# A change to a kernel

A Trainium2 kernel in raw Bass. Each change is traced through the code before it is run; then its result is given, and at the end why.

## The inputs

From the reference program:

~~~python
kernel_name = 'mk_xattn_ffn_d1_seqx_r8_4426e5'
~~~

The reference program's inputs, by name, type and shape:

~~~text
x: float32 [64, 128, 128]
ctx_1024: float32 [64, 120, 128]
mask_BxS2_bf0: bool [64, 120]
L0_xattn_Wq: float32 [128, 128]
L0_xattn_bq: float32 [128]
L0_xattn_Wk: float32 [128, 128]
L0_xattn_bk: float32 [128]
L0_xattn_Wv: float32 [128, 128]
L0_xattn_bv: float32 [128]
L0_xattn_Wo: float32 [128, 128]
L0_xattn_bo: float32 [128]
L0_ffn_Wr: float32 [8, 128]
L0_ffn_W1: float32 [8, 128, 512]
L0_ffn_b1: float32 [8, 512]
L0_ffn_W2: float32 [8, 512, 128]
L0_ffn_b2: float32 [8, 128]
~~~

## The kernel

This version passes the check below. Parts that the changes do not touch are left out, as marked.

~~~python
from contextlib import ExitStack
import concourse.bass as bass
from concourse import mybir
F32 = mybir.dt.float32
F32R = mybir.dt.float32r
U32 = mybir.dt.uint32
I32 = mybir.dt.int32
BF16 = mybir.dt.bfloat16
ALU = mybir.AluOpType
ACT = mybir.ActivationFunctionType
AX = mybir.AxisListType
P = 128
MASKED = -float(2**100)
EPS = 1e-5
# ... lines 15 to 24 left out
def moe_attention(nc, x, ctx, mask, maskT, Wq, Wk, bqk, Wv, bv, Wo, bo, Wr, W1, b12, W2, out):
    S, B, D = x.shape
    KL = ctx.shape[2]
    E, _, HID = W1.shape
    H, DH = 16, 8
    G, J = 4, 4
    R = 32
    NHI, NLO, MSK = 3, 7, 11
    NCH = B // 2
# ... lines 34 to 38 left out
    REGION = NTOK + TB
    SPARE = E * REGION
# ... lines 41 to 47 stand in the diff
    K2 = 2 * KL
    NK = N2 + K2
    NP = 6
    ND = 4
    NC = 3
    with ExitStack() as st:
        sb = lambda name, shape, dt=F32: st.enter_context(nc.sbuf_tensor(name, shape, dt))
        sem = lambda name: st.enter_context(nc.semaphore(name))
        two = lambda name: [sem(f"{name}{k}") for k in range(2)]
        four = lambda name: [sem(f"{name}{k}") for k in range(4)]
        xres = sb("xres", [P, B, D])
        x2s = sb("x2s", [P, N2])
        xn = [sb(f"xn{k}", [P, 2, D]) for k in range(2)]
        rows = [sb(f"rows{k}", [P, 2, 2, ROW]) for k in range(4)]
# ... lines 62 to 64 left out
        dense = [sb(f"dense{k}", [P, G, NK], F32R) for k in range(ND)]
# ... lines 66 to 71 left out
        mx = [sb(f"mx{k}", [P, J, G, 2]) for k in range(2)]
# ... lines 73 to 75 left out
        on = sb("on", [P, H, DH])
# ... lines 77 to 87 left out
        ident = sb("ident", [P, P])
        wrT = sb("wrT", [P, E])
        stats = sb("stats", [P, 4, 6])
        mv = sb("mv", [P, 4, 2])
# ... lines 92 to 100 stand in the diff
        tsum = sb("tsum", [P, 2])
        tinv = sb("tinv", [P, 2])
        tidx = sb("tidx", [P, 2, 8], U32)
        pick = sb("pick", [P, 4])
        hot = sb("hot", [P, 2, 2, E], BF16)
        taken = sb("taken", [P, 2, E], BF16)
        taken2 = sb("taken2", [P, E], BF16)
        before = sb("before", [P, E], BF16)
# ... lines 109 to 111 left out
        eidx = sb("eidx", [P, E])
# ... lines 113 to 117 left out
        idf = sb("idf", [P, 4])
# ... lines 119 to 142 left out
        wsp = sb("wsp", [P, 2, 2, HID], F32R)
        hid = sb("hid", [P, 2, HID])
# ... lines 145 to 160 left out
        bank = [st.enter_context(nc.psum_tensor(f"bank{k}", [P, 512], F32)) for k in range(8)]
# ... lines 162 to 164 left out
        narrow = bank[5]
        small = bank[6:8]
        ysum = (bank[5], bank[7])
        rl_at, pos_at = slice(S, S + 2 * E), slice(S + 2 * E, S + 4 * E)
        w_in, w_in2, wqk_in, bias_in = (sem(k) for k in ("w_in", "w_in2", "wqk_in", "bias_in"))
        dense_set, kb_zero, qb_zero, pad_set = sem("dense_set"), sem("kb_zero"), sem("qb_zero"), sem("pad_set")
        x_in, ctx_in = four("x_in"), [sem(f"ctx_in{k}") for k in range(NC)]
# ... lines 172 to 190 stand in the diff
        zrow_done, spare_done, b_in = sem("zrow_done"), sem("spare_done"), sem("b_in")
        wraw_in, wsplit, wsave = two("wraw_in"), sem("wsplit"), two("wsave")
        cnt_full, tables, tails, tail_done, early_full, led = (
            sem(k) for k in ("cnt_full", "tables", "tails", "tail_done", "early_full", "led"))
        x_tile, w1_tile, w2_tile, b_tile, y_out = four("x_tile"), four("w1_tile"), four("w2_tile"), four("b_tile"), four("y_out")
        xt_full, xt_hi, xt_lo, id_done = (sem(k) for k in ("xt_full", "xt_hi", "xt_lo", "id_done"))
        h_full, h_hi, h_val, h_lo = sem("h_full"), sem("h_hi"), sem("h_val"), sem("h_lo")
        yt_full, yt_taken, yr_full, yr_taken = sem("yt_full"), sem("yt_taken"), sem("yr_full"), sem("yr_taken")
        y_in, fin_a, fin_b = [sem(f"y_in{k}") for k in range(4)], sem("fin_a"), sem("fin_b")
# ... lines 200 to 204 left out
        SLOTS = range(-4, NCH + 4)
        XGROUPS = [(0, 1), (1, 2), (2, 4)] + [(a, a + 4) for a in range(4, NCH, 4)]
        XGROUP = {c: i for i, (a, b) in enumerate(XGROUPS) for c in range(a, b)}
        WUNITS = {2 * u: u for u in range(2 * E)}
        def chunk(c):
            return 0 <= c < NCH
# ... lines 211 to 229 left out
        def _(sp):
            def load_x(i):
                a, b = XGROUPS[i]
# ... lines 233 to 239 stand in the diff
                else:
                    sp.wait_ge(b_full, 8 * (c - ND + 1))
                sp.wait_ge(hi_done, 2 * c + 1)
# ... lines 243 to 248 stand in the diff
                sp.dma_start(d[1::4, :, :].bitcast(F32), comp[:, NK:2 * NK].bitcast(F32)).then_inc(dn_in[c % 2], 16)
            def key_blocks(c):
                if c < 2:
                    sp.wait_ge(kb_zero, c + 1)
                else:
                    sp.wait_ge(w_full, 8 * (c - 1))
# ... lines 255 to 263 stand in the diff
                if c < 2:
                    sp.wait_ge(qb_zero, c + 1)
                else:
                    sp.wait_ge(b_full, 8 * (c - 1))
                for j in range(J):
                    sp.dma_start(qb[c % 2][R * j:R * j + R, j, :, :].bitcast(F32),
                                 dense[c % ND][R * j:R * j + R, :, 0:N2].bitcast(F32)).then_inc(qblk[c % 2], 16)
            def maxima(c):
                sp.wait_ge(nm_split, 2 * c + 2)
                sp.wait_ge(qblk[c % 2], 64 * (c // 2 + 1))
                for half, row in ((0, NHI), (1, NLO)):
                    sp.dma_start(qb[c % 2][row:row + 1].rearrange("a j g (b q) -> a (j g b) q", b=2).bitcast(F32),
                                 negm[c % 2][:, half, :].bitcast(F32)).then_inc(mrow[c % 2], 16)
# ... lines 277 to 286 left out
            sp.dma_start(bob[:, :], bo.rearrange("(a n) -> a n", a=1).to_broadcast([P, D])).then_inc(w_in2, 16)
            sp.wait_ge(mask_f, 1)
            sp.dma_start(maskd.bitcast(F32), maskf[:, :].bitcast(F32)).then_inc(mask_dram, 16)
# ... lines 290 to 299 stand in the diff
                if n == -2:
                    sp.dma_start(wrT[:, :], Wr).then_inc(w_in, 16)
# ... lines 302 to 311 left out
                if n + 1 in WUNITS:
                    u = WUNITS[n + 1]
                    if u >= 2:
# ... lines 315 to 330 stand in the diff
                sp.wait_ge(wsave[w], 16 * E)
            sp.wait_ge(b_in, 16)
# ... lines 333 to 341 left out
            def step(t, n):
# ... lines 343 to 350 left out
                def routed_to(last):
                    for k in range(4):
                        sp.wait_ge(scat[k], 64 * ((last - k) // 4 + 1))
                if n == -1:
# ... lines 355 to 361 stand in the diff
                    second(start[1])
                    routed_to(NCH - 3)
                    load_rows(start[1])
                    sp.wait_ge(b_full, 8 * NCH)
# ... lines 366 to 417 left out
        def _(pool):
# ... lines 419 to 424 left out
            def pads(k):
                g.tensor_copy(dense[k][:, :, 0:N2], ident[:, MSK:MSK + 1].rearrange("p (g a) -> p g a", g=1).to_broadcast([P, G, N2])).then_inc(dense_set, 1)
                g.tensor_copy(dense[k][:, :, N2:NK], ones_k[:, :].rearrange("p (g a) -> p g a", g=1).to_broadcast([P, G, K2])).then_inc(dense_set, 1)
# ... lines 428 to 450 left out
            def add_bias(c):
                pool.wait_ge(lnx_done, c + 1)
                for b in range(2):
                    xb = xres[:, 2 * c + b:2 * c + b + 1, :]
                    last = g.tensor_tensor(xb, xb, bob[:, :].rearrange("p (a d) -> p a d", a=1), ALU.add)
                last.then_inc(xbo_done, 1)
            def scatter(r, parts):
                if 0 in parts:
                    pool.wait_ge(pos_done, r + 1)
                for bk in parts:
                    g.indirect_dma_start(xd, bass.IndirectOffsetOnAxis(ap=posi[r % 4][:, bk:bk + 1], axis=0),
                                         rows[r % 4][:, bk // 2, bk % 2, :], None,
                                         bounds_check=SPARE - 1, oob_is_err=False).then_inc(scat[r % 4], 16)
# ... lines 464 to 516 stand in the diff
                f = t + d
# ... lines 518 to 521 left out
                g.tensor_copy(idt[f.phase][:, :], xrow[f.phase][:, :, D:D + 1].bitcast(I32).rearrange("p n a -> p (n a)")).then_inc(id_done, 1)
# ... lines 523 to 537 left out
        def _(dve):
# ... lines 539 to 549 left out
            def normalise(w):
                src = small[0][:, :].rearrange("p (h r) -> p h r", h=H)
                dve.wait_ge(ott_full, w + 1)
                v.reciprocal(rden[:].rearrange("p g j -> p (g j)"), src[:, :, DH]).then_inc(rc_done, 1)
                dve.wait_ge(rc_done, w + 1)
                dve.wait_ge(ont_full, w)
                v.tensor_tensor(on[:], src[:, :, 0:DH],
                                rden[:].rearrange("p g (j a) -> p (g j) a", a=1).to_broadcast([P, H, DH]),
                                ALU.mult).then_inc(on_done, 1)
            def residual(w):
                dve.wait_ge(wo_full, w + 1)
                dve.wait_ge(xbo_done, w // 2 + 1)
                xb = xres[:, w:w + 1, :].rearrange("p a d -> p (a d)")
                v.tensor_tensor(xb, small[1][:, 0:D], xb, ALU.add).then_inc(x1_done, 1)
            def low(c):
                dve.wait_ge(hi_done, 2 * c + 2)
                for i, (at, to) in enumerate(((slice(0, N2), 0), (slice(N2, NK), NK + N2))):
                    hi = comp[:, NK:NK + N2] if i == 0 else comp[:, N2:NK]
                    v.scalar_tensor_tensor(comp[:, to:to + at.stop - at.start], narrow[:, at], bias_qk[:, i:i + 1], hi,
                                           ALU.add, ALU.subtract).then_inc(lo_done, 1)
            def best(c, u):
                if not chunk(c):
                    return
                b, gg = divmod(u, G)
                m = 8 * c + u
                dve.wait_ge(w_full, m + 1)
                if u == 0:
                    dve.wait_ge(nm_full, max(c - 1, 0))
                v.tensor_reduce(mx[c % 2][:, :, gg, b], wide[m % 2][:, 0:J * KL].rearrange("p (j k) -> p j k", j=J),
# ... lines 579 to 585 stand in the diff
            def todo(n):
                out = []
                if chunk(n + 4):
                    out += [(b, xres[:, 2 * (n + 4) + b:2 * (n + 4) + b + 1, :]) for b in range(2)]
                if chunk(n - 2):
                    out += [(2 + b, xres[:, 2 * (n - 2) + b:2 * (n - 2) + b + 1, :]) for b in range(2)]
                return out
            def moments(n):
# ... lines 594 to 596 left out
                if chunk(n + 4):
                    k = XGROUP[n + 4]
# ... lines 599 to 604 stand in the diff
            def gather(n):
                i = n + 4
                if not todo(n):
# ... lines 608 to 667 stand in the diff
                if k == 0:
                    dve.wait_ge(pos_full, r + 1)
                    v.tensor_tensor(place[:], narrow[:, pos_at].rearrange("p (b e) -> p b e", b=2),
                                    region[:].rearrange("p (a e) -> p a e", a=1).to_broadcast([P, 2, E]), ALU.add).then_inc(pos_taken, 1)
                    if r == NCH - EARLY:
                        dve.wait_ge(early_full, 1)
                    v.tensor_tensor(before[:, :], before[:, :], taken2[:, :], ALU.add).then_inc(pos_chain, 1)
                elif k == 1:
                    dve.wait_ge(pos_taken, r + 1)
                    for b in range(2):
                        last = v.tensor_tensor(placed[:, 2 * b:2 * b + 2, :], hot[:, b, :, :],
# ... lines 679 to 688 left out
            def choose(r):
                dve.wait_ge(rl_full, r + 1)
                lg = narrow[:, rl_at].rearrange("p (b e) -> p b e", b=2)
                for b in range(2):
                    last = v.max(top[:, b, :], lg[:, b, :])
                last.then_inc(top_max, 1)
                dve.wait_ge(top_max, r + 1)
                for b in range(2):
                    last = v.max_index(tidx[:, b, :], top[:, b, :], lg[:, b, :])
                last.then_inc(rl_taken, 1)
                v.tensor_tensor(topd[:], top[:], top[:, :, 0:1].to_broadcast([P, 2, E]), ALU.subtract).then_inc(top_sub, 1)
            def early_lead():
# ... lines 701 to 706 left out
                v.scalar_tensor_tensor(tab_r[:, 0:HEAD], lead[:, 0:1].to_broadcast([1, HEAD]), float(REGION), lead_ofs[:, :],
                                       ALU.mult, ALU.add).then_inc(led, 1)
                link(v.tensor_scalar(lead_at[:, 0:E], eidx[0:1, :], lead[:, 0:1], None, ALU.is_equal))
                put(v.tensor_scalar(lead_row[:, :], lead_at[:, 0:1], float(HEAD * TB), None, ALU.mult))
# ... lines 711 to 755 stand in the diff
            put(v.memset(mv[:], 1.0))
# ... lines 757 to 771 left out
            def output_bias():
                dve.wait_ge(w_in2, 32)
                dve.wait_ge(bo_done, 1)
                v.tensor_tensor(bob[:, :], heads[:, 0:D], bob[:, :], ALU.add).then_inc(bo_done, 1)
# ... lines 776 to 841 left out
        def _(act):
# ... lines 843 to 849 left out
            def exponential(c, t):
                if not chunk(c):
                    return
                i = 8 * c + t
                act.wait_ge(b_full, i + 1)
                if i >= NP:
                    act.wait_ge(pv_done, (i - NP) // 4 + 1)
                if i == 0:
                    act.wait_ge(mcol_done, 1)
                a.activation(pt[i % NP][:].rearrange("p j q -> p (j q)"), scores[t % 2][0:KL, :], ACT.Exp,
                             bias=mcol[:, 2 * c + t // G:2 * c + t // G + 1], scale=SCALE).then_inc(exp_done, 1)
# ... lines 861 to 879 left out
            def take_heads(w):
                act.wait_ge(pv_done, w + 1)
                if w >= 2:
                    act.wait_ge(ott_full, w - 1)
                a.activation(ots[w % 2][:].rearrange("p g q -> p (g q)"), heads[:, :], ACT.Copy).then_inc(ot_taken, 1)
            def take_on(w):
                act.wait_ge(ont_full, w + 1)
                if w:
                    act.wait_ge(wo_full, w)
# ... lines 889 to 895 stand in the diff
                    last = a.activation(xn[f % 2][:, b, :], xres[:, 2 * f + b, :], ACT.Identity,
                                        bias=shift[:, b:b + 1], scale=ys[1][:, b:b + 1])
# ... lines 898 to 904 stand in the diff
                    last = a.activation(rows[r % 4][:, b, 0, 0:D], xres[:, 2 * r + b, :], ACT.Identity,
                                        bias=shift[:, 2 + b:3 + b], scale=ys[1][:, 2 + b:3 + b])
                last.then_inc(ln2_done, 1)
# ... lines 908 to 946 stand in the diff
                if after(n, d, 2):
                    act.wait_ge(h_full, f.count(HC, -HC))
                a.activation(xTh[f.parity], bank[4][:, :], ACT.Copy).then_inc(xt_hi, 1)
# ... lines 950 to 976 left out
        def _(pe):
            t_ = nc.tensor
            pe.wait_ge(ident_done, 2)
            def output_bias():
                pe.wait_ge(w_in, 2 * 16)
# ... lines 982 to 991 stand in the diff
            def project(c):
                pe.wait_ge(hx_done, c + 1)
                if c == 0:
# ... lines 995 to 1004 stand in the diff
                pe.wait_ge(ctx_in[p % NC], 16 * (p // NC + 1))
                t_.matmul(narrow[:, 0:N2], wraw[:, 0, :], xT[c % 2][:, :], start=True, stop=True)
# ... lines 1007 to 1049 stand in the diff
                    pe.wait_ge(w_free, m - 1)
                t_.matmul(wide[m % 2][:, 0:J * KL].rearrange("p (j k) -> p j k", j=J), dense[c % ND][:, g, b * S:(b + 1) * S],
                          kb[c % 2][:, :, g, b * KL:(b + 1) * KL], start=True, stop=True).then_inc(w_full, 1)
            def by_key(c, t):
# ... lines 1054 to 1063 left out
            def weigh(w):
                c, b = divmod(w, 2)
                pe.wait_ge(exp_done, 4 * w + 4)
                if w == 0:
                    pe.wait_ge(bo_done, 2)
                else:
                    pe.wait_ge(ot_taken, w)
                if b == 0:
                    pe.wait_ge(v_taken, c + 1)
                for g in range(G):
                    for j in range(J):
                        last = t_.matmul(heads[R * j:R * j + R, g * S:(g + 1) * S], vs[c % 2][:, b, G * g + j, :],
                                         pt[(4 * w + g) % NP][:, j, :], start=True, stop=True, tile_position=(0, R * j))
# ... lines 1077 to 1099 stand in the diff
                    last = t_.matmul(narrow[:, rl_at.start + b * E:rl_at.start + (b + 1) * E], x2s[:, b * S:(b + 1) * S],
# ... lines 1101 to 1110 stand in the diff
                    last = t_.matmul(dst, ones[:, :], before[:, :], start=False, stop=b == 0)
                    if b:
                        last = t_.matmul(dst, ones[:, :], taken[:, 0, :], start=False, stop=True)
# ... lines 1114 to 1168 stand in the diff
                pe.wait_ge(x_tile[f.phase], f.turns(16))
                if not (n == -1 and d == 1):
                    pe.wait_ge(xt_lo, f.count(1))
# ... lines 1172 to 1176 left out
            pe.wait_ge(pos_chain, 3 * NCH - 2)
            pe.wait_ge(x2t_taken, NCH)
# ... lines 1179 to 1220 left out
def laid_out(inputs):
    import numpy as np
    a = {name: np.asarray(value) for name, value in inputs.items()}
    E, HID, D = a['L0_ffn_W2'].shape
# ... lines 1225 to 1239 left out
def kernel(**inputs):
# ... lines 1241 to 1250 left out
    B, S, D = inputs["x"].shape
# ... lines 1252 to 1255 left out
~~~

## The check

Each version is built for the chip and then run in the instruction-level simulator with its race detector on. The run must end, and the outputs must be finite and agree with the reference within bounds. A version can fail by a data race, a semaphore race, a deadlock, NaN or inf, wrong values, a read of memory that it has not written, or a refusal by the build. The simulator fills memory that was never written with NaN and refuses most reads of bytes that still belong to an earlier tile.

## Change 1, to the kernel above

~~~diff
--- before.py
+++ after.py
@@ -41,7 +41,7 @@
     ROW = D + 4
     NOWHERE = 1 << 20
     HEAD = 3
-    EARLY = 3
+    EARLY = 4
     NQ = B // TN
     SCALE = float(DH) ** -0.5
     N2 = 2 * S
@@ -92,9 +92,9 @@
         ve = sb("ve", [P, 4])
         minus_half = sb("minus_half", [P, 4])
         ys = [sb(f"y{k}", [P, 4]) for k in range(2)]
-        yy = sb("yy", [P, 4])
+        yy = [sb(f"yy{k}", [P, 4]) for k in range(3)]
+        neg = sb("neg", [P, 4])
         shift = sb("shift", [P, 4])
-        vyy = sb("vyy", [P, 4])
         top = sb("top", [P, 2, 8])
         topd = sb("topd", [P, 2, 8])
         tope = sb("tope", [P, 2, 8])
@@ -172,19 +172,20 @@
         mask_in, mask_f, mask_dram, mcol_done = sem("mask_in"), sem("mask_f"), sem("mask_dram"), sem("mcol_done")
         mask_row = two("mask_row")
         ident_done, bo_done, half_done, vs_zero = sem("ident_done"), sem("bo_done"), sem("half_done"), sem("vs_zero")
-        st_done, ag_done, ve_done, root_done, nt_done, lnx_done, ln2_done, dve_chain = (
-            sem(k) for k in ("st_done", "ag_done", "ve_done", "root_done", "nt_done", "lnx_done", "ln2_done", "dve_chain"))
+        st_done, ag_done, ln_chain, nt_done, lnx_done, ln2_done, dve_chain = (
+            sem(k) for k in ("st_done", "ag_done", "ln_chain", "nt_done", "lnx_done", "ln2_done", "dve_chain"))
         tx_full, hx_done, pj_full, hi_done, lo_done, xbo_done = (
             sem(k) for k in ("tx_full", "hx_done", "pj_full", "hi_done", "lo_done", "xbo_done"))
         w_full, w_free = sem("w_full"), sem("w_free")
-        dn_in, qblk, kblk, mrow = two("dn_in"), two("qblk"), two("kblk"), two("mrow")
+        dn_in, qblk, kblk, kfirst, mrow = two("dn_in"), two("qblk"), two("kblk"), two("kfirst"), two("mrow")
         v_full, v_taken = sem("v_full"), sem("v_taken")
         nm_full, nm_split = sem("nm_full"), sem("nm_split")
         b_full, exp_done, pv_done = sem("b_full"), sem("exp_done"), sem("pv_done")
         ot_taken, ott_full, rc_done, on_done = sem("ot_taken"), sem("ott_full"), sem("rc_done"), sem("on_done")
         ont_full, ont_taken, wo_full, x1_done = sem("ont_full"), sem("ont_taken"), sem("wo_full"), sem("x1_done")
         x2t_full, x2t_taken, rl_full, rl_taken = sem("x2t_full"), sem("x2t_taken"), sem("rl_full"), sem("rl_taken")
-        top_max, top_sub, top_exp, top_chain, routed = (sem(k) for k in ("top_max", "top_sub", "top_exp", "top_chain", "routed"))
+        top_max, top_sub, top_exp, pick_chain, share_chain, routed = (
+            sem(k) for k in ("top_max", "top_sub", "top_exp", "pick_chain", "share_chain", "routed"))
         pos_full, pos_taken, pos_chain, pos_done, kept = (
             sem(k) for k in ("pos_full", "pos_taken", "pos_chain", "pos_done", "kept"))
         scat, rows2 = four("scat"), sem("rows2")
@@ -233,7 +234,7 @@
                 sp.dma_start(xres[:, 2 * a:2 * b, :], x[:, 2 * a:2 * b, :]).then_inc(x_in[i % 4], 16)
             def load_ctx(p):
                 sp.dma_start(ctxr[p % NC][:, :, :], ctx[:, 4 * p:4 * p + 4, :].rearrange("d (c b) k -> d c (b k)", c=2)).then_inc(ctx_in[p % NC], 16)
-            def spread(c):
+            def spread_high(c):
                 d = dense[c % ND][:]
                 if c < ND:
                     sp.wait_ge(dense_set, 2 * (c + 1))
@@ -243,6 +244,8 @@
                 sp.dma_start(d[2::4, :, 0:N2].bitcast(F32), comp[:, NK:NK + N2].bitcast(F32)).then_inc(dn_in[c % 2], 16)
                 sp.wait_ge(hi_done, 2 * c + 2)
                 sp.dma_start(d[2::4, :, N2:NK].bitcast(F32), comp[:, N2:NK].bitcast(F32)).then_inc(dn_in[c % 2], 16)
+            def spread_low(c):
+                d = dense[c % ND][:]
                 sp.wait_ge(lo_done, 2 * c + 1)
                 sp.dma_start(d[0::4, :, :].bitcast(F32), comp[:, 0:NK].bitcast(F32)).then_inc(dn_in[c % 2], 16)
                 sp.wait_ge(lo_done, 2 * c + 2)
@@ -255,9 +258,11 @@
                 sp.wait_ge(dn_in[c % 2], 64 * (c // 2 + 1))
                 for j in range(J):
                     sp.dma_start(kb[c % 2][R * j:R * j + R, j, :, :].bitcast(F32),
-                                 dense[c % ND][R * j:R * j + R, :, N2:NK].bitcast(F32)).then_inc(kblk[c % 2], 16)
+                                 dense[c % ND][R * j:R * j + R, :, N2:NK].bitcast(F32)).then_inc((kblk if j else kfirst)[c % 2], 16)
             def mask_rows(c):
-                sp.wait_ge(kblk[c % 2], 64 * (c // 2 + 1))
+                if c == 0:
+                    sp.wait_ge(mask_dram, 16)
+                sp.wait_ge(kfirst[c % 2], 16 * (c // 2 + 1))
                 sp.dma_start(kb[c % 2][MSK:MSK + 1].rearrange("a j g n -> a (j g) n").bitcast(F32),
                              maskd.bitcast(F32)[2 * c:2 * c + 2, :].rearrange("(a g b) k -> a g (b k)", a=1, g=1).to_broadcast([1, G * J, K2])).then_inc(mask_row[c % 2], 16)
             def query_blocks(c):
@@ -290,10 +295,6 @@
             def slot(n):
                 if chunk(n + 1):
                     query_blocks(n + 1)
-                if n == -2:
-                    sp.wait_ge(mask_dram, 16)
-                if chunk(n + 2):
-                    mask_rows(n + 2)
                 if n == -3:
                     load_x(3)
                     load_ctx(1)
@@ -315,16 +316,19 @@
                         sp.wait_ge(wsplit, 2 * u - 2)
                     sp.dma_start(hid[:, u % 2, :], (W1, W2)[u % 2][u // 2]).then_inc(wraw_in[u % 2], 16)
                 if chunk(n + 3):
-                    spread(n + 3)
+                    spread_high(n + 3)
+                if chunk(n + 1):
+                    maxima(n + 1)
+                if chunk(n + 3):
+                    spread_low(n + 3)
                 if n - 1 in WUNITS:
                     u = WUNITS[n - 1]
                     sp.wait_ge(wsplit, 2 * u + 2)
                     sp.dma_start(wd[u // 2].rearrange("p (k w n) -> p k w n", k=2, w=2)[:, :, u % 2, :].bitcast(F32),
                                  wsp[:, :, u % 2, :].bitcast(F32)).then_inc(wsave[u % 2], 16)
-                if chunk(n + 1):
-                    maxima(n + 1)
                 if chunk(n + 3):
                     key_blocks(n + 3)
+                    mask_rows(n + 3)
             for n in SLOTS:
                 slot(n)
             for w in range(2):
@@ -355,7 +359,7 @@
                     start = [t + d for d in range(1, 5)]
                     sp.wait_ge(led, 1)
                     first(start[0])
-                    routed_to(NCH - 1 - EARLY)
+                    routed_to(NCH - 4)
                     load_rows(start[0])
                     second(start[0])
                     first(start[1])
@@ -464,53 +468,67 @@
             def root(n):
                 i = n + 4
                 pool.wait_ge(ag_done, i + 1)
-                if i:
-                    pool.wait_ge(nt_done, 4 * i)
-                g.tensor_scalar(ve[:, :], mv[:, :, 1], 1.0, EPS, ALU.mult, ALU.add).then_inc(ve_done, 1)
-                pool.wait_ge(ve_done, i + 1)
-                g.tensor_tensor(ys[0][:, :], ve[:, :], minus_half[:, :], ALU.pow).then_inc(root_done, 1)
+                g.tensor_scalar(ve[:, :], mv[:, :, 1], 1.0, EPS, ALU.mult, ALU.add).then_inc(ln_chain, 1)
+                pool.wait_ge(ln_chain, 6 * i + 1)
+                g.tensor_tensor(ys[0][:, :], ve[:, :], minus_half[:, :], ALU.pow).then_inc(ln_chain, 1)
+                pool.wait_ge(ln_chain, 6 * i + 2)
+                g.tensor_tensor(yy[0][:, :], ve[:, :], ys[0][:, :], ALU.mult).then_inc(ln_chain, 1)
+                pool.wait_ge(ln_chain, 6 * i + 3)
+                g.tensor_tensor(yy[1][:, :], yy[0][:, :], ys[0][:, :], ALU.mult).then_inc(ln_chain, 1)
+                pool.wait_ge(ln_chain, 6 * i + 4)
+                g.tensor_scalar(yy[2][:, :], yy[1][:, :], 0.5, -1.5, ALU.mult, ALU.add).then_inc(ln_chain, 1)
+                pool.wait_ge(ln_chain, 6 * i + 5)
+                g.tensor_tensor(neg[:, :], yy[2][:, :], ys[0][:, :], ALU.mult).then_inc(ln_chain, 1)
+                pool.wait_ge(ln_chain, 6 * i + 6)
+                if chunk(n + 3):
+                    pool.wait_ge(lnx_done, n + 4)
+                if chunk(n - 3):
+                    pool.wait_ge(ln2_done, n - 2)
+                g.tensor_scalar(ys[1][:, :], neg[:, :], -1.0, 0.0, ALU.mult, ALU.add)
+                g.tensor_tensor(shift[:, :], mv[:, :, 0], neg[:, :], ALU.mult).then_inc(nt_done, 1)
             pool.wait_ge(half_done, 1)
             pool.wait_ge(pad_set, 1)
             pads(0)
+            def copy_rows(r):
+                pool.wait_ge(ln2_done, r + 1)
+                rw = rows[r % 4]
+                g.tensor_scalar(rw[:, :, 1, 0:D], rw[:, :, 0, 0:D], 1.0, 0.0, ALU.mult, ALU.add).then_inc(rows2, 1)
+                g.tensor_scalar(rw[:, :, :, D:D + 1].bitcast(I32).rearrange("p b k a -> p (b k a)"), idf[:, :], 1.0, 0.0, ALU.mult, ALU.add).then_inc(rows2, 1)
+                pool.wait_ge(rows2, 3 * r + 2)
+                g.tensor_scalar(idf[:, :], idf[:, :], 1.0, 4.0, ALU.mult, ALU.add).then_inc(rows2, 1)
+                pool.wait_ge(rows2, 3 * r + 3)
+            def split_weights(u):
+                e, w = divmod(u, 2)
+                pool.wait_ge(wraw_in[w], 16 * (e + 1))
+                if e >= 1:
+                    pool.wait_ge(wsave[w], 16 * e)
+                g.tensor_scalar(wsp[:, 0, w, :], hid[:, w, :], 1.0, 0.0, ALU.mult, ALU.add).then_inc(wsplit, 1)
+                pool.wait_ge(wsplit, 2 * u + 1)
+                g.tensor_tensor(wsp[:, 1, w, :], hid[:, w, :], wsp[:, 0, w, :], ALU.subtract).then_inc(wsplit, 1)
             def slot(n):
-                if chunk(n - 4):
-                    scatter(n - 4, (1,) if chunk(n - 1) else (1, 2, 3) if n < NCH + 3 else ())
+                if n == -4:
+                    pads(1)
+                late = chunk(n - 5) and n <= NCH
+                if late:
+                    scatter(n - 5, (2,))
+                if chunk(n - 3):
+                    copy_rows(n - 3)
+                if chunk(n):
+                    if n == 0:
+                        pool.wait_ge(bo_done, 2)
+                    add_bias(n)
+                if late:
+                    scatter(n - 5, (3,))
                 if n <= NCH + 1:
                     root(n)
-                if n == -4:
-                    pads(1)
                 if n == -3:
                     pads(2)
                     pads(3)
                     set_up()
-                if chunk(n - 4) and chunk(n - 1):
-                    scatter(n - 4, (2,))
-                if chunk(n):
-                    if n == 0:
-                        pool.wait_ge(bo_done, 2)
-                    add_bias(n)
-                if chunk(n - 4) and chunk(n - 1):
-                    scatter(n - 4, (3,))
                 if n in WUNITS:
-                    u = WUNITS[n]
-                    e, w = divmod(u, 2)
-                    pool.wait_ge(wraw_in[w], 16 * (e + 1))
-                    if e >= 1:
-                        pool.wait_ge(wsave[w], 16 * e)
-                    g.tensor_scalar(wsp[:, 0, w, :], hid[:, w, :], 1.0, 0.0, ALU.mult, ALU.add).then_inc(wsplit, 1)
-                    pool.wait_ge(wsplit, 2 * u + 1)
-                    g.tensor_tensor(wsp[:, 1, w, :], hid[:, w, :], wsp[:, 0, w, :], ALU.subtract).then_inc(wsplit, 1)
-                if chunk(n - 2):
-                    r = n - 2
-                    pool.wait_ge(ln2_done, r + 1)
-                    rw = rows[r % 4]
-                    g.tensor_scalar(rw[:, :, 1, 0:D], rw[:, :, 0, 0:D], 1.0, 0.0, ALU.mult, ALU.add).then_inc(rows2, 1)
-                    g.tensor_scalar(rw[:, :, :, D:D + 1].bitcast(I32).rearrange("p b k a -> p (b k a)"), idf[:, :], 1.0, 0.0, ALU.mult, ALU.add).then_inc(rows2, 1)
-                    pool.wait_ge(rows2, 3 * r + 2)
-                    g.tensor_scalar(idf[:, :], idf[:, :], 1.0, 4.0, ALU.mult, ALU.add).then_inc(rows2, 1)
-                    pool.wait_ge(rows2, 3 * r + 3)
-                if chunk(n - 3):
-                    scatter(n - 3, (0,) if n < NCH + 2 else range(4))
+                    split_weights(WUNITS[n])
+                if chunk(n - 4):
+                    scatter(n - 4, (0, 1) if n < NCH else range(4))
             for n in SLOTS:
                 slot(n)
             def keep_places(t, n, d):
@@ -579,7 +597,7 @@
                                 op=ALU.max, axis=AX.X).then_inc(w_free, 1)
             def minus_max(c):
                 dve.wait_ge(nm_full, c + 1)
-                nsrc = narrow[0:J * G * 2, 0:S]
+                nsrc = small[1][0:J * G * 2, 0:S]
                 v.tensor_scalar(negm[c % 2][:, 0, :], nsrc, -1.0, None, ALU.mult).then_inc(nm_split, 1)
                 dve.wait_ge(nm_split, 2 * c + 1)
                 v.scalar_tensor_tensor(negm[c % 2][:, 1, :], nsrc, -1.0, negm[c % 2][:, 0, :], ALU.mult, ALU.subtract).then_inc(nm_split, 1)
@@ -599,6 +617,8 @@
                     dve.wait_ge(x_in[k % 4], 16 * (k // 4 + 1))
                 if chunk(n - 2):
                     dve.wait_ge(x1_done, 2 * (n - 2) + 2)
+                if i:
+                    dve.wait_ge(ag_done, i)
                 for b, src in todo(n):
                     last = v.bn_stats(stats[:, b, :], src.rearrange("p a d -> p (a d)"))
                 last.then_inc(st_done, 1)
@@ -608,60 +628,42 @@
                     return
                 dve.wait_ge(st_done, i + 1)
                 if i:
-                    dve.wait_ge(nt_done, 4 * i)
+                    dve.wait_ge(nt_done, i)
                 for b, _ in todo(n):
                     last = v.bn_aggr(mv[:, b, :], stats[:, b, :])
                 last.then_inc(ag_done, 1)
-            def newton(n, k):
-                i = n + 4
-                if not todo(n):
-                    return
-                if k == 0:
-                    dve.wait_ge(root_done, i + 1)
-                    last = v.tensor_tensor(yy[:, :], ys[0][:, :], ys[0][:, :], ALU.mult)
-                elif k == 1:
-                    dve.wait_ge(nt_done, 4 * i + 1)
-                    last = v.scalar_tensor_tensor(vyy[:, :], yy[:, :], -0.5, ve[:, :], ALU.mult, ALU.mult)
-                elif k == 2:
-                    dve.wait_ge(nt_done, 4 * i + 2)
-                    if chunk(n + 3):
-                        dve.wait_ge(lnx_done, n + 4)
-                    if chunk(n - 3):
-                        dve.wait_ge(ln2_done, n - 2)
-                    last = v.scalar_tensor_tensor(ys[1][:, :], vyy[:, :], 1.5, ys[0][:, :], ALU.add, ALU.mult)
-                else:
-                    dve.wait_ge(nt_done, 4 * i + 3)
-                    last = v.scalar_tensor_tensor(shift[:, :], mv[:, :, 0], -1.0, ys[1][:, :], ALU.mult, ALU.mult)
-                last.then_inc(nt_done, 1)
             def route(r, k):
                 if not chunk(r):
                     return
                 if k == 0:
                     dve.wait_ge(rl_taken, r + 1)
-                    v.tensor_copy(pick[:, :].rearrange("p (b k) -> p b k", b=2), tidx[:, :, 0:2]).then_inc(top_chain, 1)
+                    v.tensor_copy(pick[:, :].rearrange("p (b k) -> p b k", b=2), tidx[:, :, 0:2]).then_inc(pick_chain, 1)
                 elif k == 1:
-                    dve.wait_ge(top_exp, r + 1)
-                    v.tensor_reduce(tsum[:, :], tope[:], op=ALU.add, axis=AX.X).then_inc(top_chain, 1)
-                elif k == 2:
-                    dve.wait_ge(top_chain, 6 * r + 2)
-                    v.reciprocal(tinv[:, :], tsum[:, :]).then_inc(top_chain, 1)
-                elif k == 3:
+                    dve.wait_ge(pick_chain, 4 * r + 1)
                     if r:
                         dve.wait_ge(pos_done, r)
                     v.tensor_tensor(hot[:].rearrange("p b k e -> p (b k) e"), pick[:, :].rearrange("p (k a) -> p k a", a=1).to_broadcast([P, 4, E]),
-                                    eidx[:].rearrange("p (a e) -> p a e", a=1).to_broadcast([P, 4, E]), ALU.is_equal).then_inc(top_chain, 1)
+                                    eidx[:].rearrange("p (a e) -> p a e", a=1).to_broadcast([P, 4, E]), ALU.is_equal).then_inc(pick_chain, 1)
+                elif k == 2:
+                    dve.wait_ge(pick_chain, 4 * r + 2)
+                    if r:
+                        dve.wait_ge(pos_chain, 3 * r)
+                    v.tensor_tensor(taken[:], hot[:, :, 0, :], hot[:, :, 1, :], ALU.add).then_inc(pick_chain, 1)
+                elif k == 3:
+                    dve.wait_ge(pick_chain, 4 * r + 3)
+                    v.tensor_tensor(taken2[:, :], taken[:, 0, :], taken[:, 1, :], ALU.add).then_inc(pick_chain, 1)
                 elif k == 4:
-                    dve.wait_ge(top_chain, 6 * r + 4)
+                    dve.wait_ge(top_exp, r + 1)
+                    v.tensor_reduce(tsum[:, :], tope[:], op=ALU.add, axis=AX.X).then_inc(share_chain, 1)
+                elif k == 5:
+                    dve.wait_ge(share_chain, 2 * r + 1)
+                    v.reciprocal(tinv[:, :], tsum[:, :]).then_inc(share_chain, 1)
+                else:
+                    dve.wait_ge(share_chain, 2 * r + 2)
                     dve.wait_ge(ln2_done, r + 1)
                     v.tensor_tensor(rows[r % 4][:, :, :, D + 1], tope[:, :, 0:2],
                                     tinv[:].rearrange("p (b a) -> p b a", a=1).to_broadcast([P, 2, 2]),
                                     ALU.mult).then_inc(routed, 1)
-                    if r:
-                        dve.wait_ge(pos_chain, 3 * r)
-                    v.tensor_tensor(taken[:], hot[:, :, 0, :], hot[:, :, 1, :], ALU.add).then_inc(top_chain, 1)
-                else:
-                    dve.wait_ge(top_chain, 6 * r + 5)
-                    v.tensor_tensor(taken2[:, :], taken[:, 0, :], taken[:, 1, :], ALU.add).then_inc(top_chain, 1)
             def position(r, k):
                 if not chunk(r):
                     return
@@ -711,45 +713,42 @@
                 put(v.tensor_tensor(lead_step[:, :], lead_at[:, 1:E + 1], lead_at[:, 0:E], ALU.subtract))
                 settle()
             def slot(n):
+                if chunk(n - 1):
+                    normalise(2 * n - 2)
+                if chunk(n - 2):
+                    residual(2 * n - 3)
+                route(n - 4, 0)
                 best(n + 1, 4)
+                route(n - 4, 1)
+                best(n + 1, 5)
+                route(n - 4, 2)
+                moments(n)
+                route(n - 4, 3)
+                gather(n)
+                position(n - 4, 0)
+                best(n + 1, 6)
+                best(n + 1, 7)
+                position(n - 4, 1)
+                route(n - 4, 4)
                 if chunk(n - 1):
-                    normalise(2 * (n - 1))
-                moments(n)
-                best(n + 1, 5)
-                route(n - 3, 0)
-                gather(n)
-                route(n - 3, 1)
-                best(n + 1, 6)
-                route(n - 3, 2)
-                route(n - 3, 3)
-                newton(n, 0)
-                best(n + 1, 7)
-                newton(n, 1)
-                route(n - 3, 4)
+                    normalise(2 * n - 1)
+                if chunk(n + 1):
+                    minus_max(n + 1)
                 if chunk(n + 3):
                     low(n + 3)
-                newton(n, 2)
-                route(n - 3, 5)
-                newton(n, 3)
+                route(n - 4, 5)
+                best(n + 2, 0)
+                position(n - 4, 2)
+                route(n - 4, 6)
+                best(n + 2, 1)
+                position(n - 4, 3)
                 if chunk(n - 1):
-                    residual(2 * (n - 1))
-                best(n + 2, 0)
-                if chunk(n - 1):
-                    normalise(2 * (n - 1) + 1)
-                if chunk(n + 1):
-                    minus_max(n + 1)
-                best(n + 2, 1)
+                    residual(2 * n - 2)
                 best(n + 2, 2)
-                position(n - 3, 0)
-                position(n - 3, 1)
                 best(n + 2, 3)
-                position(n - 3, 2)
-                if chunk(n - 1):
-                    residual(2 * (n - 1) + 1)
-                position(n - 3, 3)
-                if chunk(n - 2):
-                    choose(n - 2)
-                if n - 3 == NCH - 1 - EARLY:
+                if chunk(n - 3):
+                    choose(n - 3)
+                if n - 4 == NCH - 1 - EARLY:
                     early_lead()
             dve.wait_ge(ident_done, 2)
             v.tensor_tensor(ones_k[:, :], ident[:, NHI:NHI + 1], ident[:, NLO:NLO + 1], ALU.add).then_inc(pad_set, 1)
@@ -889,7 +888,7 @@
                 a.activation(onT[:, :], small[1][:, 0:S], ACT.Copy).then_inc(ont_taken, 1)
             def norm_x(n):
                 f = n + 4
-                act.wait_ge(nt_done, 4 * f + 4)
+                act.wait_ge(nt_done, f + 1)
                 if f >= 2:
                     act.wait_ge(tx_full, f - 1)
                 for b in range(2):
@@ -898,7 +897,7 @@
                 last.then_inc(lnx_done, 1)
             def norm_rows(n):
                 r = n - 2
-                act.wait_ge(nt_done, 4 * (n + 4) + 4)
+                act.wait_ge(nt_done, n + 5)
                 if r >= 4:
                     act.wait_ge(scat[r % 4], 64 * (r // 4))
                 for b in range(2):
@@ -908,39 +907,42 @@
             def top_exps(r):
                 act.wait_ge(top_sub, r + 1)
                 a.activation(tope[:].rearrange("p b e -> p (b e)"), topd[:].rearrange("p b e -> p (b e)"), ACT.Exp).then_inc(top_exp, 1)
+            def take_rows(r):
+                act.wait_ge(x2t_full, r + 1)
+                if r:
+                    act.wait_ge(rl_full, r)
+                a.activation(x2s[:, :], small[0][:, 0:N2], ACT.Copy).then_inc(x2t_taken, 1)
             def slot(n):
                 exponential(n, 0)
+                if chunk(n - 4):
+                    top_exps(n - 4)
+                exponential(n, 1)
+                if chunk(n - 1):
+                    take_heads(2 * n - 1)
                 if chunk(n - 3):
-                    top_exps(n - 3)
+                    take_rows(n - 3)
                 if chunk(n + 3):
                     take_x(n + 3)
-                exponential(n, 1)
+                exponential(n, 2)
+                exponential(n, 3)
+                if chunk(n - 1):
+                    take_on(2 * n - 2)
                 if chunk(n + 3):
                     high(n + 3)
-                exponential(n, 2)
-                if chunk(n - 1):
-                    take_heads(2 * (n - 1) + 1)
-                    take_on(2 * (n - 1))
-                exponential(n, 3)
+                exponential(n, 4)
+                exponential(n, 5)
+                if chunk(n):
+                    take_heads(2 * n)
                 if chunk(n + 1):
                     take_values(n + 1)
                 if chunk(n + 4):
                     norm_x(n)
-                exponential(n, 4)
+                exponential(n, 6)
+                if chunk(n - 1):
+                    take_on(2 * n - 1)
+                exponential(n, 7)
                 if chunk(n - 2):
                     norm_rows(n)
-                exponential(n, 5)
-                exponential(n, 6)
-                if chunk(n):
-                    take_heads(2 * n)
-                if chunk(n - 1):
-                    take_on(2 * (n - 1) + 1)
-                exponential(n, 7)
-                if chunk(n - 2):
-                    act.wait_ge(x2t_full, n - 1)
-                    if n >= 3:
-                        act.wait_ge(rl_full, n - 2)
-                    a.activation(x2s[:, :], small[0][:, 0:N2], ACT.Copy).then_inc(x2t_taken, 1)
             def upper_x(t, n, d):
                 f = t + d
                 act.wait_ge(xt_full, f.count(1, 1))
@@ -982,10 +984,13 @@
                 pe.wait_ge(w_in2, 32)
                 t_.matmul(heads[:, 0:D], bvT[:, :], wraw[:, 3, :], start=True, stop=True).then_inc(bo_done, 1)
             def turn_chunk(f):
+                n = f - 3
                 pe.wait_ge(lnx_done, f + 1)
                 pe.wait_ge(hx_done, f)
-                if f >= 5:
-                    pe.wait_ge(x1_done, 2 * (f - 5) + 2)
+                if chunk(n - 2):
+                    pe.wait_ge(x1_done, 2 * n - 2)
+                elif chunk(n):
+                    pe.wait_ge(nm_split, 2 * n + 2)
                 for b in range(2):
                     last = t_.transpose(small[1][:, b * S:(b + 1) * S], xn[f % 2][:, b, :], ident[:, :])
                 last.then_inc(tx_full, 1)
@@ -995,10 +1000,6 @@
                     pe.wait_ge(wqk_in, 32)
                 else:
                     pe.wait_ge(lo_done, 2 * c)
-                if c >= 3:
-                    pe.wait_ge(nm_split, 2 * (c - 3) + 2)
-                if c >= 6:
-                    pe.wait_ge(rl_taken, c - 5)
                 if c >= 7:
                     pe.wait_ge(pos_taken, c - 6)
                 p = c // 2
@@ -1007,43 +1008,49 @@
                 t_.matmul(narrow[:, N2:NK], wraw[:, 1, :], ctxr[p % NC][:, c % 2, :], start=True, stop=True).then_inc(pj_full, 1)
             def values(c):
                 if c >= 2:
-                    pe.wait_ge(on_done, 2 * (c - 2) + 1)
-                elif c == 0:
+                    pe.wait_ge(on_done, 2 * (c - 1))
+                elif c == 1:
+                    pe.wait_ge(v_taken, 1)
+                else:
                     pe.wait_ge(w_in, 2 * 16)
                 for b in range(2):
                     last = t_.matmul(small[0][0:KL, b * D:(b + 1) * D],
                                      ctxr[(c // 2) % NC][:, c % 2, b * KL:(b + 1) * KL], wraw[:, 2, :], start=True, stop=True)
                 last.then_inc(v_full, 1)
             def turn_heads(w):
+                c, b = divmod(w, 2)
                 pe.wait_ge(ot_taken, w + 1)
-                c, b = divmod(w, 2)
-                if b:
-                    if chunk(c + 2):
-                        pe.wait_ge(v_taken, c + 3)
-                    else:
-                        pe.wait_ge(on_done, w)
-                elif chunk(c - 2):
+                if b == 0 and chunk(c + 1):
+                    pe.wait_ge(v_taken, c + 2)
+                elif b and chunk(c - 2):
                     pe.wait_ge(x2t_taken, c - 1)
-                elif w:
+                else:
                     pe.wait_ge(on_done, w)
-                else:
-                    pe.wait_ge(v_taken, 2)
                 for g in range(G):
                     last = t_.transpose(small[0][:, g * P:(g + 1) * P], ots[w % 2][:, g, :], ident[:, :])
                 last.then_inc(ott_full, 1)
             def turn_on(w):
+                c, b = divmod(w, 2)
                 pe.wait_ge(on_done, w + 1)
-                pe.wait_ge(x1_done, w)
+                if b:
+                    pe.wait_ge(x1_done, w)
+                elif chunk(c + 4):
+                    pe.wait_ge(hx_done, c + 5)
+                else:
+                    pe.wait_ge(x1_done, w)
                 t_.transpose(small[1][:, 0:S], on[:].rearrange("p h d -> p (h d)"), ident[:, :]).then_inc(ont_full, 1)
             def project_out(w):
+                c, b = divmod(w, 2)
                 pe.wait_ge(ont_taken, w + 1)
+                if b == 0 and chunk(c + 2):
+                    pe.wait_ge(nm_split, 2 * (c + 2) + 2)
                 t_.matmul(small[1][:, 0:D], onT[:, :], wraw[:, 3, :], start=True, stop=True).then_inc(wo_full, 1)
             def by_query(c, u):
                 if not chunk(c):
                     return
                 b, g = divmod(u, G)
                 if u == 0:
-                    pe.wait_ge(kblk[c % 2], 64 * (c // 2 + 1))
+                    pe.wait_ge(kblk[c % 2], 48 * (c // 2 + 1))
                     pe.wait_ge(mask_row[c % 2], 16 * (c // 2 + 1))
                 m = 8 * c + u
                 if m >= 2:
@@ -1077,23 +1084,25 @@
                 last.then_inc(pv_done, 1)
             def turn_maxima(c):
                 pe.wait_ge(w_free, 8 * c + 8)
-                if chunk(c + 2):
-                    pe.wait_ge(lo_done, 2 * (c + 2) + 2)
-                elif chunk(c - 4):
-                    pe.wait_ge(rl_taken, c - 3)
-                t_.transpose(narrow[0:J * G * 2, 0:S], mx[c % 2][:].rearrange("p j g b -> p (j g b)"), ident[:, :]).then_inc(nm_full, 1)
+                if chunk(c - 2):
+                    pe.wait_ge(ont_taken, 2 * (c - 2) + 1)
+                else:
+                    pe.wait_ge(hx_done, c + 3)
+                t_.transpose(small[1][0:J * G * 2, 0:S], mx[c % 2][:].rearrange("p j g b -> p (j g b)"), ident[:, :]).then_inc(nm_full, 1)
             def turn_rows(r):
                 pe.wait_ge(ln2_done, r + 1)
-                pe.wait_ge(on_done, min(2 * (r + 1) + 2, 2 * NCH))
+                pe.wait_ge(on_done, min(2 * (r + 2) + 1, 2 * NCH))
+                if r:
+                    pe.wait_ge(x2t_taken, r)
                 for b in range(2):
                     last = t_.transpose(small[0][:, b * S:(b + 1) * S], rows[r % 4][:, b, 0, 0:D], ident[:, :])
                 last.then_inc(x2t_full, 1)
             def logits(r):
                 pe.wait_ge(x2t_taken, r + 1)
+                if chunk(r + 6):
+                    pe.wait_ge(lo_done, 2 * (r + 6) + 2)
                 if r:
                     pe.wait_ge(pos_taken, r)
-                else:
-                    pe.wait_ge(nm_split, 2 * (r + 3) + 2)
                 if r == 0:
                     pe.wait_ge(w_in, 3 * 16)
                 for b in range(2):
@@ -1101,10 +1110,8 @@
                                      wrT[:, :], start=True, stop=True)
                 last.then_inc(rl_full, 1)
             def earlier(r):
-                pe.wait_ge(top_chain, 6 * r + 6)
+                pe.wait_ge(pick_chain, 4 * r + 4)
                 pe.wait_ge(rl_taken, r + 1)
-                if chunk(r + 4):
-                    pe.wait_ge(nm_split, 2 * (r + 4) + 2)
                 for b in range(2):
                     dst = narrow[:, pos_at.start + b * E:pos_at.start + (b + 1) * E]
                     t_.matmul(dst, tri[:, :], taken[:, b, :], start=True, stop=False)
@@ -1114,55 +1121,55 @@
                 last.then_inc(pos_full, 1)
             def slot(n):
                 by_key(n, 0)
+                by_key(n, 1)
+                if chunk(n - 2):
+                    project_out(2 * n - 3)
                 by_query(n + 1, 4)
+                by_query(n + 1, 5)
+                if chunk(n - 1):
+                    weigh(2 * n - 1)
+                if n == -1:
+                    output_bias()
+                if chunk(n - 3):
+                    turn_rows(n - 3)
                 if chunk(n + 3):
                     turn_chunk(n + 3)
-                by_key(n, 1)
-                by_query(n + 1, 5)
+                if chunk(n - 4):
+                    earlier(n - 4)
+                by_key(n, 2)
+                by_key(n, 3)
+                by_query(n + 1, 6)
+                by_query(n + 1, 7)
                 if chunk(n - 1):
-                    weigh(2 * (n - 1) + 1)
-                if n == -1:
-                    output_bias()
+                    turn_on(2 * n - 2)
                 if chunk(n + 3):
                     project(n + 3)
-                by_key(n, 2)
-                by_query(n + 1, 6)
                 if chunk(n - 1):
-                    turn_on(2 * (n - 1))
-                if chunk(n + 1):
-                    values(n + 1)
-                by_key(n, 3)
-                by_query(n + 1, 7)
-                if chunk(n - 1):
-                    project_out(2 * (n - 1))
+                    turn_heads(2 * n - 1)
                 by_key(n, 4)
-                by_query(n + 2, 0)
-                if chunk(n - 1):
-                    turn_heads(2 * (n - 1) + 1)
+                by_key(n, 5)
                 if chunk(n + 1):
                     turn_maxima(n + 1)
-                by_key(n, 5)
+                by_query(n + 2, 0)
                 by_query(n + 2, 1)
                 if chunk(n):
                     weigh(2 * n)
+                if chunk(n - 1):
+                    project_out(2 * n - 2)
+                if chunk(n + 1):
+                    values(n + 1)
                 by_key(n, 6)
+                by_key(n, 7)
                 by_query(n + 2, 2)
-                if chunk(n - 1):
-                    turn_on(2 * (n - 1) + 1)
-                if chunk(n - 2):
-                    turn_rows(n - 2)
-                if chunk(n - 3):
-                    earlier(n - 3)
-                by_key(n, 7)
                 by_query(n + 2, 3)
                 if chunk(n - 1):
-                    project_out(2 * (n - 1) + 1)
-                if chunk(n - 2):
-                    logits(n - 2)
+                    turn_on(2 * n - 1)
+                if chunk(n - 3):
+                    logits(n - 3)
                 if chunk(n):
                     turn_heads(2 * n)
-                if n - 3 == NCH - 1 - EARLY:
-                    pe.wait_ge(pos_chain, 3 * (n - 3) + 1)
+                if n - 4 == NCH - 1 - EARLY:
+                    pe.wait_ge(pos_chain, 3 * (n - 4) + 1)
                     t_.matmul(wide[0][:, 0:E], ones[:, :], before[:, :], start=True, stop=True).then_inc(early_full, 1)
             def turn_x(t, n, d):
                 f = t + d
~~~

### Trace

1. Hunks in order.
- EARLY 3→4.
- `yy` becomes three tiles, `neg` is added, `vyy` goes.
- Semaphores: `ln_chain`, `kfirst` (two), `pick_chain`, `share_chain` come; `ve_done`, `root_done`, `top_chain` go (net +2).
- SP: `spread` is split around `maxima`; `key_blocks` j=0 increments `kfirst`; `mask_rows` moves to slot n for chunk n+3; the start-up wait becomes `routed_to(NCH - 4)`.
- Pool: the Newton step moves into `root`; `copy_rows`, scatters and weight splits are reordered.
- DVE: maxima are read from `small[1]`; `newton` is removed; `route` has seven parts; routing runs a slot later.
- ACT: new order, `take_rows`.
- PE: new order and new bank waits on `small[0]`, `small[1]`, `narrow`.

2. Key and mask blocks. j=0 writes `kb` rows 0–31 at j=0; j=1..3 write rows 32–127. `MSK` is row 11, so the mask DMA overlaps j=0 only, and `sp.wait_ge(kfirst[c % 2], 16 * (c // 2 + 1))` covers it. Three DMAs remain on `kblk`: 48 per chunk matches. Is j=0 covered for `by_query`? `mask_row` was issued after that wait, so yes. For c=0 `mask_dram` is awaited, and its DMA precedes the slots.

3. `root`. There are six `ln_chain` increments per call, and waits 6i+1..6i+6 stand before each dependent read. Algebra: yy2 = 0.5·v·y² − 1.5, neg = −y1, ys[1] = −neg, shift = mean·neg; signs agree with the removed code. `ys[1]` has no increment of its own, but `shift` follows on the same queue, each Q7 core handles the same 16 partitions in sequence, and `nt_done` comes from the later instruction. Overwriting `ys[1]` and `shift` waits `lnx_done` n+4 (norm_x(n-1)) and `ln2_done` n-2 (norm_rows(n-3-th row chunk, slot n-1)). Rewriting `mv` waits `nt_done` i; `ve` waits `ag_done` i+1, which follows that. ACT waits f+1 and n+5, both equal to i+1. The removed `nt_done` wait in Pool is thus carried by `ag_done`.

4. `small[1]`, PE order in slot n: project_out(2n-3), turn_chunk(n+3), turn_on(2n-2), turn_maxima(n+1), project_out(2n-2), turn_on(2n-1).
- turn_chunk: `x1_done` 2n-2 means residual(2n-3) has read. At n=0 and 1 it waits `nm_split` 2 and 4, the maxima of chunks 0 and 1. Earlier slots use `hx_done` f.
- turn_on(2n-2): `hx_done` c+5 = n+4, take_x(n+3); at the tail `x1_done` 2n-2.
- turn_maxima(n+1): `ont_taken` 2n-1, take_on(2n-2); for c=0 and 1, `hx_done` 3 and 4.
- project_out(2n-2): `nm_split` 2(n+1)+2. turn_on(2n-1): `x1_done` 2n-1. project_out(2n-1): `ont_taken` 2n.
Each write names the preceding reader.

5. `small[0]`: turn_rows(n-3), turn_heads(2n-1), values(n+1), turn_heads(2n).
- turn_rows: `on_done` 2n-1, i.e. normalise(2n-2), capped at 2·NCH at the tail, plus `x2t_taken` r.
- turn_heads(2n-1): `x2t_taken` n-2, or `on_done` 2n-1 before rows exist.
- values(n+1): `on_done` 2n; c=1 waits `v_taken` 1.
- turn_heads(2n): `v_taken` n+2, at the last chunk `on_done` 2n.
No reader is skipped.

6. `narrow`: earlier(n-4), project(n+3), logits(n-3). earlier waits `rl_taken` n-3 (choose(n-4)). project c≥7 waits `pos_taken` c-6 = n-3, and `lo_done` 2c. logits waits `lo_done` for chunk r+6 = n+3 and `pos_taken` r. First trip: slot 3 runs project(6), then logits(0) after `lo_done` 14; slot 4 runs earlier(0) after `rl_taken` 1. The removed `nm_split` waits belonged to the maxima that left this bank. The accumulation groups of `earlier` close one after another, so a second `start=True` harms nothing.

7. Routing. `pick_chain` counts four, `share_chain` two; waits 4r+1..4r+4 and 2r+1, 2r+2 fit. `taken` is rewritten after `pos_chain` 3r, whose first increment for a chunk follows `pos_full`, so PE has read it. `tope` is rewritten only after choose(r+1), which DVE issues after part 6; `topd` is rewritten after part 4 saw `top_exp`. Can a scatter miss the shares? Part 6 precedes position part 3; the line raising `pos_done` is left out, so that place is not fully shown. The old order kept the shares before all position parts.

8. Scatters. Parts 0,1 of chunk r go at slot r+4, 2,3 at r+5. At n=NCH the late pair belongs to NCH-5, and NCH-4 goes whole; none is lost or doubled. norm_rows(r) at slot r+2 waits `scat` 64·(r//4); the older chunk's last parts are issued at Pool slot r+1, earlier. copy_rows(n-3) waits `ln2_done` n-2.

9. EARLY. early_lead runs at n-4 = NCH-5, slot NCH-1. `wide[0]` is idle there: turn_maxima(NCH-1) waited `w_free` 8·NCH. position(NCH-4, 0) waits `early_full` before changing `before`, and NCH-EARLY is that chunk. The old expression was also NCH-4, so `routed_to` is equal. The lead may now be another expert; its rows' capacity code is partly left out.

10. Deadlock, middle slot. PE reaches by_query(n+1,5) after take_on(2n-3) of ACT's previous slot. DVE frees parts 4, 5, then routes to `pick_chain`, letting PE pass earlier(n-4) to by_query 6. gather needs root(n-1), whose inputs are from slot n-1. turn_on(2n-2) precedes project, and take_on precedes high, so neither inverts. exp(n,2) needs `pv_done` 2n from weigh(2n-1), already issued; exp(n,6) needs weigh(2n), before by_key 6. ACT's take_values precedes norm_x; values needs normalise(2n-1), which needs turn_heads(2n-1) alone. take_on(2n-1) before exp 7 needs by_key 7, which needs exp 5. residual(2n-2) sits after best(n+2,1), and project_out(2n-2) after by_query 1. SP: maxima(n+1) waits `nm_split`, and minus_max precedes low on DVE, hence maxima before spread_low agrees. No cycle appears.

11. Tail. choose(NCH-1) is in slot NCH+2, earlier and position in NCH+3, the last slot; `pos_chain` 3·NCH-2 is reached. `x2t_taken` NCH implies the last residual through `ag_done` and `ln2_done`, so the later use of bank 7 stays ordered.

12. Weighing. No printed line shows a fault. The riskiest new access is the maxima transpose into `small[1]`, closed by `pe.wait_ge(ont_taken, 2 * (c - 2) + 1)` before it and `pe.wait_ge(nm_split, 2 * (c + 2) + 2)` after it. Remaining doubt lies in the left-out `pos_done` line and the second phase. The forecast is a pass.

Verdict before the run: it passes the check (chance of passing: 83 in 100).

### Result

The version passed the check. It also gave the right result on a Trainium2 chip.

## Why change 1 passed

A near version failed with a data race:

~~~text
RaceCondition: Single-core race (core 0)
WRITE(rows0) without proper synchronization with prior op WRITE(rows0) which is DVE instruction #1369, but this WRITE is only synchronized with DVE instructions through #1345. The current op is SDMA packets on HWDGE queue of SP (qSPDynamicHW) engines 0,1,2,3,4,5,6,7,8,9,10,11,12,13,14,15 (#550 on engine 0).
Prior Instruction I-6902 : DVE TensorTensor wait:S[ln2_done]>=29 out=[dt.float32@rows0_set+129:[[528, 128], [132, 4]]] in=[dt.float32@tope_set:[[16, 128], [8, 2], [1, 2]], dt.float32@tinv_set:[[2, 128], [1, 2], [0, 2]]] op=AluOpType.mult  update:S[routed]++1
[cut]
~~~

From that version to this one:

~~~diff
--- before.py
+++ after.py
@@ -360,5 +360,5 @@
                     sp.wait_ge(led, 1)
                     first(start[0])
-                    routed_to(NCH - 1 - EARLY)
+                    routed_to(NCH - 4)
                     load_rows(start[0])
                     second(start[0])
@@ -1172,6 +1172,4 @@
                     pe.wait_ge(pos_chain, 3 * (n - 4) + 1)
                     t_.matmul(wide[0][:, 0:E], ones[:, :], before[:, :], start=True, stop=True).then_inc(early_full, 1)
-            for n in SLOTS:
-                slot(n)
             def turn_x(t, n, d):
                 f = t + d
~~~

The easiest place to break is the reuse of the `rows` buffers when SP starts the expert phase. Change 1 raises `EARLY` to 4. Had SP kept `routed_to(NCH - 1 - EARLY)`, its target would have slipped from NCH-4 to NCH-5. The line that holds is `routed_to(NCH - 4)`.

The near version keeps the old expression. Its message shows an SP DMA writing `rows0`, unordered with a DVE multiply that waited `ln2_done` >= 29 and incremented `routed`. That is the share write of `route`, r = 28, and 28 % 4 = 0 gives `rows0`. `NCH = B // 2` is 32 here, and 28 is then NCH-4.

By `64 * ((last - k) // 4 + 1)` with k = 0, `last` 27 asks `scat[0]` for 448, which ends at chunk 24. `last` 28 asks for 512, which includes chunk 28. The DMA is likely `load_rows(start[0])`.

The rule is from the code and the message: the row buffer may be refilled only after its last chunk's scatters. Those scatters wait on `pos_done`, whose raising line is not printed; its order after the share write is supported by the passing run. How the slot-loop hunk affects the near version is not visible in the printed lines.

The trace in hindsight. The forecast was right. Step 9 decided the place the near run broke: "The old expression was also NCH-4, so `routed_to` is equal" recounts as NCH-1-3 = NCH-4. It closed the equality without naming the `rows` reuse it guards, and step 12 ranked the `small[1]` transpose as riskier, so the trace met this risk only in passing.

One clause of step 10 is false: `normalise(2n-1)` does not need `turn_heads(2n-1)` alone, because `dve.wait_ge(ont_full, w)` also makes it wait for `turn_on(2n-2)`. PE issues that transpose before `turn_heads(2n-1)` in the same slot, so the conclusion of no cycle stands.

Step 7 left open whether scatters can miss the shares, since the line raising `pos_done` is unseen; step 9 left open the capacity code for the new lead. The simulator pass settles both for this check, and the chip run gave the right result. Step 10 partly rests on the left-out body of `by_key`.

To carry over. When a pipeline constant changes, list every expression built from it and ask whether each means that stage or a fixed buffer depth. Here the SP wait before refilling `rows` had to stay at NCH-4 while `EARLY` moved.
